# A change to a kernel

A Trainium2 kernel in Tile. Each change is traced through the code before it is run; then its result is given, and at the end why.

## The inputs

From the reference program:

~~~python
kernel_name = 'mk_adj_preln_d2_adj_512_1dd73d'
~~~

The reference program's inputs, by name, type and shape:

~~~text
x: float32 [128, 128, 512]
adj: float32 [128, 128, 128]
L0_gnn_W: float32 [8, 512, 64]
L0_gnn_b: float32 [8, 64]
L0_gnn_a_self: float32 [8, 64]
L0_gnn_a_neigh: float32 [8, 64]
L1_gnn_W1: float32 [1024, 512]
L1_gnn_b1: float32 [1024]
L1_gnn_gamma: float32 [1024]
L1_gnn_beta: float32 [1024]
L1_gnn_W2: float32 [512, 1024]
L1_gnn_b2: float32 [512]
~~~

## The kernel

This version passes the check below.

~~~python
from contextlib import ExitStack
import concourse.bass as bass
import concourse.tile as tile
from concourse import mybir
from concourse.masks import make_identity
from concourse._compat import with_exitstack
F32 = mybir.dt.float32
AF = mybir.ActivationFunctionType
ALU = mybir.AluOpType
AX = mybir.AxisListType
P = 128
B = 32
NB = P // B
EPS = 1e-5
NEG_BIG = 1e10
SLOPE = 0.2
TINY = 1e-37
G = 2
STEP = 22.4
DIRECT = 4
class Order:
    def __init__(self):
        self.todo = []
    def at(self, place, fn, *args):
        self.todo.append((place, len(self.todo), fn, args))
    def issue(self):
        for _, _, fn, args in sorted(self.todo, key=lambda t: t[:2]):
            fn(*args)
@with_exitstack
def gat_then_hypergraph_kernel(
    ctx: ExitStack,
    tc: tile.TileContext,
    x: bass.AP,
    adj: bass.AP,
    w0: bass.AP,
    b0: bass.AP,
    a_self: bass.AP,
    a_neigh: bass.AP,
    w1t: bass.AP,
    b1: bass.AP,
    gamma: bass.AP,
    beta: bass.AP,
    w2t: bass.AP,
    b2: bass.AP,
    out: bass.AP,
):
    nc = tc.nc
    N, C, F = x.shape
    H, _, U = w0.shape
    DH = w1t.shape[1]
    KF = F // P
    KH = DH // P
    HB = H // 2
    FB = HB * U
    QH = H // 4
    E = 2 * HB
    U1 = U + 1
    const = ctx.enter_context(tc.tile_pool(name="const", bufs=1))
    io = ctx.enter_context(tc.tile_pool(name="io", bufs=8))
    wk = ctx.enter_context(tc.tile_pool(name="wk", bufs=2))
    dr = ctx.enter_context(tc.tile_pool(name="dr", bufs=2, space=bass.MemoryType.DRAM))
    gp = ctx.enter_context(tc.tile_pool(name="gp", bufs=2))
    sm = ctx.enter_context(tc.tile_pool(name="sm", bufs=4))
    ps = ctx.enter_context(tc.tile_pool(name="ps", bufs=4, space=bass.MemoryType.PSUM))
    pa = ctx.enter_context(tc.tile_pool(name="pa", bufs=1, space=bass.MemoryType.PSUM))
    ctx.enter_context(tc.manual_schedule())
    def psum(name):
        return ps.tile([P, 512], F32, tag="ps", name=name)
    def psum4(name):
        return pa.tile([P, 4, 512], F32, tag="pa", name=name)
    ident = const.tile([P, P], F32, name="ident")
    make_identity(nc, ident)
    neghalf = const.tile([P, 1], F32, name="neghalf")
    nc.gpsimd.memset(neghalf, -0.5)
    S = [dict() for _ in range(N)]
    SP = [dict() for _ in range(N // G)]
    def load_x(n):
        S[n]["xt"] = io.tile([P, F], F32, tag="xt", name=f"xt_{n}")
        nc.sync.dma_start(S[n]["xt"], x[n])
    def load_adj(g):
        s = SP[g]
        s["at"] = gp.tile([P, G, P], F32, tag="at", name=f"at_{g}")
        nc.sync.dma_start(s["at"], adj[g * G : (g + 1) * G].rearrange("n c e -> c n e"))
        s["w"] = gp.tile([P, G, P], F32, tag="w", name=f"w_{g}")
        nc.sync.dma_start(s["w"], adj[g * G : (g + 1) * G, 0, :].partition_broadcast(P))
    load_x(0)
    ROWS = (a_self, a_neigh, b0, b1, b2)
    rows = const.tile([1, 4 * F + DH], F32, name="rows")
    gb = const.tile([2 * KH, P], F32, name="gb")
    at_row = 0
    row_of = []
    for v in ROWS:
        flat = v.rearrange("h u -> (h u)") if len(v.shape) == 2 else v
        width = flat.shape[0]
        nc.scalar.dma_start(rows[:, at_row : at_row + width], flat.unsqueeze(0))
        row_of.append(at_row)
        at_row += width
    load_adj(0)
    w0_sb = const.tile([P, KF, 2, FB + E], F32, name="w0_sb")
    w1_sb = const.tile([P, KF, DH], F32, name="w1_sb")
    w2_sb = const.tile([P, KH, F], F32, name="w2_sb")
    def load_w0(k):
        for b in range(2):
            nc.sync.dma_start(
                w0_sb[:, k, b, 0:FB].rearrange("p (h u) -> p h u", h=HB),
                w0[b * HB : (b + 1) * HB, k * P : (k + 1) * P, :].rearrange(
                    "h p u -> p h u"
                ),
            )
    def load_w1():
        nc.sync.dma_start(w1_sb, w1t.rearrange("(k p) h -> p k h", p=P))
    def load_w2():
        nc.sync.dma_start(gb[0:KH], gamma.rearrange("(k p) -> k p", p=P))
        nc.sync.dma_start(gb[KH : 2 * KH], beta.rearrange("(k p) -> k p", p=P))
        nc.sync.dma_start(w2_sb, w2t.rearrange("(k p) o -> p k o", p=P))
    ones = const.tile([1, P], F32, name="ones")
    nc.vector.memset(ones, 1.0)
    b0_bc = const.tile([P, F], F32, name="b0_bc")
    b1_bc = const.tile([P, DH], F32, name="b1_bc")
    b2_bc = const.tile([P, F], F32, name="b2_bc")
    bw_bc = const.tile([P, F], F32, name="bw_bc")
    gbT = const.tile([P, 2 * KH], F32, name="gbT")
    gmean = const.tile([P, KH], F32, name="gmean")
    a_bc = [psum(f"a_bc_{t}") for t in range(2)]
    an_bc = wk.tile([P, F], F32, tag="h1", name="an_bc")
    def spread(out, at):
        nc.tensor.matmul(out, ones, rows[:, at : at + F], start=True, stop=True)
    def score_rows():
        for t in range(2):
            spread(a_bc[t], row_of[t])
        nc.scalar.copy(an_bc, a_bc[1])
    def score_weights(k):
        for t in range(2):
            prod = wk.tile([P, 2, FB], F32, tag=("v", "zT")[t], name=f"prod_{t}_{k}")
            (nc.vector, nc.gpsimd)[t].tensor_tensor(
                prod,
                w0_sb[:, k, :, 0:FB],
                (a_bc[0], an_bc)[t].rearrange("p (b c) -> p b c", b=2),
                ALU.mult,
            )
            nc.vector.tensor_reduce(
                w0_sb[:, k, :, FB + t * HB : FB + (t + 1) * HB],
                prod.rearrange("p b (h u) -> p b h u", u=U),
                AX.X,
                ALU.add,
            )
    def bias_rows(i, out):
        for q in range(out.shape[1] // F):
            t = psum(f"bias_{i}_{q}")
            spread(t, row_of[i] + q * F)
            nc.scalar.copy(out[:, q * F : (q + 1) * F], t)
    def turn_gb():
        t = psum("gb_ps")
        nc.tensor.transpose(t[:, 0 : 2 * KH], gb, ident[0 : 2 * KH, 0 : 2 * KH])
        nc.vector.tensor_copy(gbT, t[:, 0 : 2 * KH])
        nc.vector.tensor_scalar(gmean, gbT[:, 0:KH], 1.0 / DH, None, ALU.mult)
    EW = P + QH
    pads = []
    for i in range(2):
        pad = const.tile([P, 2 * EW], F32, name=f"pad_{i}")
        nc.vector.memset(pad, 0.0)
        nc.vector.memset(
            pad[:, 0:P].rearrange("p (q y) -> p q y", y=32)[:, :, QH : 2 * QH], 1.0
        )
        nc.vector.memset(
            pad[:, P : 2 * P].rearrange("p (q y) -> p q y", y=32)[:, :, 0:QH], 1.0
        )
        pads.append(pad)
    dh = const.tile([P, QH], F32, name="dh")
    iq = ident.rearrange("p (q y) -> p q y", y=32)
    for j in range(QH):
        nc.vector.tensor_reduce(
            dh[:, j : j + 1], iq[:, :, j : 2 * QH : QH], AX.XY, ALU.add
        )
    diag = const.tile([P, QH, P], F32, name="diag")
    nc.vector.tensor_copy(diag, dh.unsqueeze(2).to_broadcast([P, QH, P]))
    NF = 3
    feats = []
    for i in range(NF):
        t = const.tile([P, H, U1], F32, name=f"feats_{i}")
        nc.gpsimd.memset(t[:, :, U : U + 1], 1.0)
        feats.append(t)
    sw = {}
    def second_rows(key):
        sw[key] = psum(f"{key}_ps")
        col = gbT[:, KH : 2 * KH] if key == "bw" else gmean
        for k in range(KH):
            nc.tensor.matmul(
                sw[key],
                col[:, k : k + 1].to_broadcast([P, P]),
                w2_sb[:, k],
                start=(k == 0),
                stop=(k == KH - 1),
            )
        if key == "bw":
            nc.scalar.copy(bw_bc, sw["bw"])
    def second_weights():
        for k in range(KH):
            nc.vector.scalar_tensor_tensor(
                w2_sb[:, k], w2_sb[:, k], gbT[:, k : k + 1], sw["cm"], ALU.mult, ALU.subtract
            )
    def norm_stats(n, key, pieces):
        st = sm.tile([P, len(pieces), 6], F32, tag="st", name=f"st_{key}{n}")
        for j, piece in enumerate(pieces):
            nc.vector.bn_stats(st[:, j, :], piece)
        S[n]["st" + key] = st
    def norm_rstd(n, key):
        mv = sm.tile([P, 2], F32, tag="mv", name=f"mv_{key}{n}")
        nc.vector.bn_aggr(mv, S[n].pop("st" + key))
        ve = sm.tile([P, 1], F32, tag="ve", name=f"ve_{key}{n}")
        nc.gpsimd.tensor_scalar(ve, mv[:, 1:2], EPS, None, ALU.add)
        rstd = sm.tile([P, 1], F32, tag="rstd" + key, name=f"rstd_{key}{n}")
        nc.gpsimd.tensor_tensor(rstd, ve, neghalf, ALU.pow)
        S[n]["mv" + key], S[n]["rstd" + key] = mv, rstd
    def norm_relu(n, key, out, xt):
        mv, rstd = S[n].pop("mv" + key), S[n].pop("rstd" + key)
        nmr = sm.tile([P, 1], F32, tag="nmr" + key, name=f"nmr_{key}{n}")
        nc.gpsimd.tensor_scalar(nmr, mv[:, 0:1], -1.0, rstd, ALU.mult, ALU.mult)
        nc.scalar.activation(out, xt, AF.Relu, bias=nmr, scale=rstd)
    def blocks(n, rows):
        if n < DIRECT:
            return rows.rearrange("p (k b y) -> p k b y", b=NB, y=B)
        return rows.rearrange("p (b k y) -> p k b y", b=NB, y=B)
    def send(n, key, rows, k):
        S[n][key + "r"] = rows
        if n < DIRECT:
            return
        d = dr.tile([P, NB, k * B], F32, tag=key + "d", name=f"{key}d_{n}")
        S[n][key + "d"] = d
        nc.sync.dma_start(d, rows.rearrange("p (b c) -> p b c", b=NB))
    def fetch(n, key, k):
        if n < DIRECT:
            return
        d = S[n].pop(key + "d")
        m = wk.tile(
            [P, NB, k * B], F32, tag=key + "m", name=f"{key}m_{n}", bufs=2
        )
        S[n][key + "m"] = m
        for b in range(NB):
            nc.sync.dma_start(
                m[b * B : (b + 1) * B], d[:, b, :].rearrange("(a x) r -> x a r", x=B)
            )
    def turn(n, key, k, tag, bufs=2):
        rows = S[n].pop(key + "r")
        S[n][tag] = wk.tile([P, k, P], F32, tag=tag, name=f"{tag}_{n}", bufs=bufs)
        if n < DIRECT:
            for q in range(k // 4):
                t = psum(f"{key}t_{n}_{q}")
                for j in range(4):
                    at = (q * 4 + j) * P
                    nc.tensor.transpose(t[:, j * P : (j + 1) * P], rows[:, at : at + P], ident)
                half = S[n][tag][:, q * 4 : (q + 1) * 4, :].rearrange("p k c -> p (k c)")
                if q:
                    nc.scalar.copy(half, t)
                else:
                    nc.vector.tensor_copy(half, t)
            return
        nc.vector.transpose(
            S[n][tag].rearrange("p k (a x) -> p k a x", x=B),
            S[n].pop(key + "m").rearrange("p a (k y) -> p k a y", y=B),
        )
    def adj_masks(g):
        s = SP[g]
        s["neg"] = gp.tile([P, G, P], F32, tag="neg", name=f"neg_{g}")
        nc.gpsimd.tensor_scalar(s["neg"], s["at"], 1.0, NEG_BIG, ALU.subtract, ALU.mult)
        s["hm"] = gp.tile([P, G, P], F32, tag="hm", name=f"hm_{g}")
        nc.vector.tensor_scalar(s["hm"], s["at"], 0.0, None, ALU.not_equal)
        hw = s.pop("w")
        nc.vector.tensor_tensor(hw, s["hm"], hw, ALU.mult)
        deg = sm.tile([P, G], F32, tag="deg", name=f"deg_{g}")
        nc.vector.tensor_reduce(deg, hw, AX.X, ALU.add)
        pos = sm.tile([P, G], F32, tag="pos", name=f"pos_{g}")
        nc.vector.tensor_scalar(pos, deg, 0.0, None, ALU.is_gt)
        nc.vector.tensor_scalar(deg, deg, TINY, None, ALU.max)
        nc.vector.reciprocal(deg, deg)
        s["dn"] = gp.tile([P, G], F32, tag="dn", name=f"dn_{g}", bufs=8)
        nc.vector.tensor_tensor(s["dn"], deg, pos, ALU.mult)
    def adj_turn(g):
        s = SP[g]
        s["a_ps"] = psum(f"a_{g}")
        hm = s.pop("hm")
        for i in range(G):
            nc.tensor.transpose(s["a_ps"][:, i * P : (i + 1) * P], hm[:, i, :], ident)
    def adj_weigh(g):
        s = SP[g]
        a_v = s.pop("a_ps")[:, : G * P].rearrange("p (g c) -> p g c", g=G)
        s["hmT"] = gp.tile([P, G, P], F32, tag="hmT", name=f"hmT_{g}")
        nc.scalar.copy(s["hmT"], a_v)
        be = sm.tile([P, G], F32, tag="be", name=f"be_{g}")
        nc.vector.tensor_reduce(be, s["hmT"], AX.X, ALU.add)
        nc.vector.tensor_scalar(be, be, 1.0, None, ALU.max)
        nc.vector.reciprocal(be, be)
        s["hmb"] = gp.tile([P, G, P], F32, tag="hmb", name=f"hmb_{g}")
        for i in range(G):
            nc.vector.tensor_scalar(
                s["hmb"][:, i, :], s["hmT"][:, i, :], be[:, i : i + 1], None, ALU.mult
            )
    def adj_square(g):
        s = SP[g]
        s["k_ps"] = psum(f"k_{g}")
        hmT, hmb = s.pop("hmT"), s.pop("hmb")
        for i in range(G):
            nc.tensor.matmul(
                s["k_ps"][:, i * P : (i + 1) * P],
                hmT[:, i, :],
                hmb[:, i, :],
                start=True,
                stop=True,
            )
    def adj_keep(g):
        s = SP[g]
        s["kk"] = gp.tile([P, G, P], F32, tag="kk", name=f"kk_{g}", bufs=6)
        nc.scalar.copy(
            s["kk"].rearrange("p g c -> p (g c)"), s.pop("k_ps")[:, : G * P]
        )
    def relu_x(n):
        s = S[n]
        s["xn"] = wk.tile([P, F], F32, tag="xn", name=f"xn_{n}")
        norm_relu(
            n,
            "a",
            blocks(n, s["xn"]),
            s["xt"].rearrange("p (k b y) -> p k b y", k=KF, y=B),
        )
    def features(n):
        s = S[n]
        s["f"] = psum4(f"f_{n}")
        hT = s.pop("hT")
        for k in range(KF):
            for b in range(2):
                nc.tensor.matmul(
                    s["f"][:, b, 0 : FB + E],
                    hT[:, k, :],
                    w0_sb[:, k, b, :],
                    start=(k == 0),
                    stop=(k == KF - 1),
                )
    def keep_features(n):
        s = S[n]
        f = s.pop("f")
        pad = pads[n % 2]
        for t in range(2):
            nc.vector.tensor_copy(
                pad[:, t * EW : t * EW + P]
                .rearrange("p (b q y) -> p b q y", b=2, y=32)[:, :, :, 0:QH],
                f[:, 0:2, FB + t * HB : FB + (t + 1) * HB].rearrange(
                    "p b (q j) -> p b q j", j=QH
                ),
            )
        nc.vector.tensor_tensor(
            feats[n % NF].rearrange("p (b h) u -> p b h u", b=2)[:, :, :, 0:U],
            f[:, 0:2, 0:FB].rearrange("p b (h u) -> p b h u", u=U),
            b0_bc.rearrange("p (b h u) -> p b h u", b=2, u=U),
            ALU.add,
        )
    def turn_e(n):
        s = S[n]
        s["eT"] = psum(f"eT_{n}")
        pad = pads[n % 2]
        for t in range(2):
            nc.tensor.transpose(
                s["eT"][:, t * P : (t + 1) * P], pad[:, t * P : (t + 1) * P], ident
            )
    def keep_e(n):
        s = S[n]
        eT = s.pop("eT")
        s["lt"] = wk.tile([P, P], F32, tag="lt", bufs=1, name=f"lt_{n}")
        nc.scalar.copy(s["lt"], eT[:, 0:P])
        s["rt"] = wk.tile([P, QH, P], F32, tag="rt", bufs=1, name=f"rt_{n}")
        nc.vector.tensor_tensor(
            s["rt"], diag, eT[:, P : 2 * P].unsqueeze(1).to_broadcast([P, QH, P]), ALU.mult
        )
    def scores(n):
        s = S[n]
        s["d"] = psum4(f"d_{n}")
        lt, rt = s.pop("lt"), s.pop("rt")
        for q in range(4):
            rows = slice(32 * q, 32 * q + 2 * QH)
            nc.tensor.matmul(
                s["d"][:, q, 0 : QH * P],
                lt[rows, :],
                rt[rows].rearrange("k h j -> k (h j)"),
                start=True,
                stop=True,
            )
    def leaky(n):
        s = S[n]
        d = s.pop("d")[:, :, 0 : QH * P]
        s["sc"] = wk.tile([P, H, P], F32, tag="sc", name=f"sc_{n}")
        part = s["sc"].rearrange("p (q h) j -> p q (h j)", q=4)
        nc.scalar.mul(part, d, SLOPE)
        s["dp"] = d, part
    def leaky_max(n):
        d, part = S[n].pop("dp")
        nc.vector.tensor_tensor(part, d, part, ALU.max)
    def mask(n):
        s = S[n]
        neg = SP[n // G]["neg"][:, n % G : n % G + 1, :]
        nc.gpsimd.tensor_tensor(s["sc"], s["sc"], neg.to_broadcast([P, H, P]), ALU.add)
    def row_max(n):
        s = S[n]
        s["nmx"] = sm.tile([P, H], F32, tag="nmx", name=f"nmx_{n}")
        nc.vector.tensor_reduce(s["nmx"], s["sc"], AX.X, ALU.max, negate=True)
    def exps(n):
        s = S[n]
        nmx, sc = s.pop("nmx"), s.pop("sc")
        s["pp"] = wk.tile([P, H * P], F32, tag="pp", name=f"pp_{n}")
        for h in range(H):
            nc.scalar.activation(
                blocks(n, s["pp"])[:, h],
                sc[:, h, :].rearrange("p (b y) -> p b y", y=B),
                AF.Exp,
                bias=nmx[:, h : h + 1],
            )
    def attend(n):
        s = S[n]
        s["av"] = psum4(f"av_{n}")
        pT = s.pop("pT")
        for h in range(H):
            b, j = divmod(h, HB)
            nc.tensor.matmul(
                s["av"][:, b, j * U1 : (j + 1) * U1],
                pT[:, h, :],
                feats[n % NF][:, h, :],
                start=True,
                stop=True,
            )
    def add_attention(n):
        s = S[n]
        av = s.pop("av")[:, 0:2, 0 : HB * U1].rearrange("p b (h u) -> p b h u", u=U1)
        rsum = sm.tile([P, 2, HB], F32, tag="rsum", name=f"rsum_{n}")
        nc.vector.reciprocal(rsum, av[:, :, :, U])
        o = wk.tile([P, 2, HB, U], F32, tag="o", name=f"o_{n}", bufs=1)
        for b in range(2):
            nc.vector.scalar_tensor_tensor(
                o[:, b],
                av[:, b, :, 0:U],
                0.0,
                rsum[:, b, :].unsqueeze(2).to_broadcast([P, HB, U]),
                ALU.max,
                ALU.mult,
            )
        nc.gpsimd.tensor_tensor(
            s["xt"], s["xt"], o.rearrange("p b h u -> p (b h u)"), ALU.add
        )
    def relu_h(n):
        s = S[n]
        s["h1"] = wk.tile([P, F], F32, tag="h1", name=f"h1_{n}")
        norm_relu(n, "b", s["h1"], s["xt"])
    def first_conv(n):
        s = S[n]
        s["z"] = psum(f"z_{n}")
        for k in range(KF):
            nc.tensor.matmul(
                s["z"][:, k * P : (k + 1) * P],
                s["h1"][:, k * P : (k + 1) * P],
                SP[n // G]["kk"][:, n % G, :],
                start=True,
                stop=True,
            )
    def keep_z(n):
        s = S[n]
        s["zT"] = wk.tile([P, KF, P], F32, tag="zT", name=f"zT_{n}")
        nc.scalar.copy(s["zT"].rearrange("p k c -> p (k c)"), s.pop("z"))
    def residual(n):
        s = S[n]
        nc.gpsimd.tensor_tensor(s["xt"], s["xt"], s["h1"], ALU.add)
        nc.gpsimd.tensor_tensor(s["xt"], s["xt"], b2_bc, ALU.add)
    def hidden(n, q, part):
        s = S[n]
        if part == 0:
            s[f"u{q}"] = psum(f"u_{n}_{q}")
        for k in range(part * KF // 2, (part + 1) * KF // 2):
            nc.tensor.matmul(
                s[f"u{q}"],
                s["zT"][:, k, :],
                w1_sb[:, k, q * 512 : (q + 1) * 512],
                start=(k == 0),
                stop=(k == KF - 1),
            )
    def keep_hidden(n, q):
        s = S[n]
        cols = slice(q * 512, (q + 1) * 512)
        if q == 0:
            s["r"] = wk.tile([P, DH], F32, tag="r", name=f"r_{n}")
        a = wk.tile([P, 512], F32, tag="a", name=f"a_{n}_{q}")
        nc.vector.scalar_tensor_tensor(
            a,
            s.pop(f"u{q}"),
            SP[n // G]["dn"][:, n % G : n % G + 1],
            b1_bc[:, cols],
            ALU.mult,
            ALU.add,
        )
        nc.scalar.activation(
            blocks(n, s["r"])[:, q * 4 : (q + 1) * 4],
            a.rearrange("p (k b y) -> p k b y", k=4, y=B),
            AF.Relu,
        )
    def outward(n, ks):
        s = S[n]
        if 0 in ks:
            s["vp"] = psum(f"v_{n}")
        for k in ks:
            nc.tensor.matmul(
                s["vp"],
                s["rT"][:, k, :],
                w2_sb[:, k, :],
                start=(k == 0),
                stop=(k == KH - 1),
            )
    def keep_v(n):
        s = S[n]
        s["v"] = wk.tile([P, F], F32, tag="v", name=f"v_{n}")
        s.pop("mvc")
        nc.vector.scalar_tensor_tensor(
            s["v"], s.pop("vp"), s.pop("rstdc"), bw_bc, ALU.mult, ALU.add
        )
    def second_conv(n):
        s = S[n]
        s["y"] = psum(f"y_{n}")
        nc.tensor.matmul(
            s["y"], SP[n // G]["kk"][:, n % G, :], s.pop("v"), start=True, stop=True
        )
    def finish(n):
        s = S[n]
        nc.vector.scalar_tensor_tensor(
            s["xt"],
            s.pop("y"),
            SP[n // G]["dn"][:, n % G : n % G + 1],
            s["xt"],
            ALU.mult,
            ALU.add,
        )
        nc.sync.dma_start(out[n], s.pop("xt"))
    order = Order()
    order.at(-30, score_rows)
    for k in range(KF):
        order.at(-40 + k, load_w0, k)
        order.at(-12 + k, score_weights, k)
    order.at(-12, bias_rows, 2, b0_bc)
    order.at(45, turn_gb)
    order.at(2, load_w1)
    order.at(9.5, bias_rows, 3, b1_bc)
    order.at(9.6, bias_rows, 4, b2_bc)
    order.at(24, load_w2)
    order.at(50.1, second_rows, "bw")
    order.at(58.1, second_rows, "cm")
    order.at(59, second_weights)
    for n in range(N):
        t = n * STEP
        if n % G == 0:
            g = n // G
            if g:
                order.at(t - 41, load_adj, g)
            order.at(t - 19.2, adj_masks, g)
            order.at(t - 10.8, adj_turn, g)
            order.at(t - 3.5, adj_weigh, g)
            order.at(t + 11.6, adj_square, g)
            order.at(t + 12.1, adj_keep, g)
        if n > 0:
            order.at(t - 34, load_x, n)
        order.at(t - 22, lambda n: norm_stats(n, "a", [S[n]["xt"]]), n)
        order.at(t - 21.5, norm_rstd, n, "a")
        order.at(t - 15.3, relu_x, n)
        order.at(t - 14.3, lambda n: send(n, "x", S[n].pop("xn"), KF), n)
        order.at(t - 11.3, lambda n: fetch(n, "x", KF), n)
        order.at(t - 4.6, lambda n: turn(n, "x", KF, "hT"), n)
        order.at(t, features, n)
        order.at(t + 3.6, keep_features, n)
        order.at(t + 6.2, turn_e, n)
        order.at(t + 6.5, keep_e, n)
        order.at(t + 8.2, scores, n)
        order.at(t + 8.9, leaky, n)
        order.at(t + 10.0, leaky_max, n)
        order.at(t + 11.3, mask, n)
        order.at(t + 13.7, row_max, n)
        order.at(t + 15.0, exps, n)
        order.at(t + 17.7, lambda n: send(n, "p", S[n].pop("pp"), H), n)
        order.at(t + 20.6, lambda n: fetch(n, "p", H), n)
        t += STEP
        order.at(t + 8.4, lambda n: turn(n, "p", H, "pT"), n)
        order.at(t + 15, attend, n)
        order.at(t + 16.7, add_attention, n)
        order.at(t + 19.4, lambda n: norm_stats(n, "b", [S[n]["xt"]]), n)
        order.at(t + 20.2, norm_rstd, n, "b")
        order.at(t + 21.3, relu_h, n)
        t += STEP
        order.at(t - 0.2, residual, n)
        order.at(t + 3.6, first_conv, n)
        order.at(t + 4.5, keep_z, n)
        order.at(t + 6.4, hidden, n, 0, 0)
        order.at(t + 8.8, hidden, n, 0, 1)
        order.at(t + 10.5, keep_hidden, n, 0)
        order.at(t + 12.0, hidden, n, 1, 0)
        order.at(t + 13.5, hidden, n, 1, 1)
        order.at(t + 15.2, keep_hidden, n, 1)
        order.at(t + 18.4, lambda n: send(n, "r", S[n]["r"], KH), n)
        order.at(
            t + 17.1,
            lambda n: norm_stats(
                n,
                "c",
                [S[n]["r"][:, q * 512 : (q + 1) * 512] for q in range(2)],
            ),
            n,
        )
        order.at(t + 18, norm_rstd, n, "c")
        order.at(t + 21.5, lambda n: fetch(n, "r", KH), n)
        t += STEP
        order.at(t + 12.6, lambda n: turn(n, "r", KH, "rT", 3), n)
        order.at(t + 17, outward, n, range(6))
        t += STEP
        order.at(t + 4.4, outward, n, range(6, KH))
        order.at(t + 7.2, keep_v, n)
        order.at(t + 11.0, second_conv, n)
        order.at(t + 12.0, finish, n)
    order.issue()
def kernel(**inputs):
    import numpy as np
    import concourse.bacc as bacc
    from concourse.bass_utils import run_bass_kernel_spmd
    nc = bacc.Bacc("TRN2", target_bir_lowering=False, num_devices=1)
    given = [
        ("x", inputs["x"]),
        ("adj", inputs["adj"]),
        ("w0", inputs["L0_gnn_W"]),
        ("b0", inputs["L0_gnn_b"]),
        ("a_self", inputs["L0_gnn_a_self"]),
        ("a_neigh", inputs["L0_gnn_a_neigh"]),
        ("w1t", np.asarray(inputs["L1_gnn_W1"]).T),
        ("b1", inputs["L1_gnn_b1"]),
        ("gamma", inputs["L1_gnn_gamma"]),
        ("beta", inputs["L1_gnn_beta"]),
        ("w2t", np.asarray(inputs["L1_gnn_W2"]).T),
        ("b2", inputs["L1_gnn_b2"]),
    ]
    arrays, args = {}, []
    for name, a in given:
        a = np.ascontiguousarray(a)
        arrays[f"in_{name}"] = a
        args.append(
            nc.dram_tensor(
                f"in_{name}", a.shape, mybir.dt.from_np(a.dtype), kind="ExternalInput"
            ).ap()
        )
    out = nc.dram_tensor("out_0", arrays["in_x"].shape, F32, kind="ExternalOutput").ap()
    with tile.TileContext(nc) as tc:
        gat_then_hypergraph_kernel(tc, *args, out)
    r = run_bass_kernel_spmd(nc, [arrays], core_ids=[0])
    return r.results[0]["out_0"]
~~~

## The check

Each version is built for the chip and then run in the instruction-level simulator with its race detector on. The run must end, and the outputs must be finite and agree with the reference within bounds. A version can fail by a data race, a semaphore race, a deadlock, NaN or inf, wrong values, a read of memory that it has not written, or a refusal by the build. The simulator fills memory that was never written with NaN and refuses most reads of bytes that still belong to an earlier tile. Tile gives a tile its slot at its first write; tiles of one tag take their slots in the order in which the code first writes them, while other ready work may be reordered; a deadlock over slots is found when the kernel is built. The race detector takes semaphore waits and drains, with what follows from them, as order. Queue order serves between TensorE's matmuls and transposes, except in the row-tile case below; on another engine it does not order a compute instruction's write after an earlier compute instruction's read, whatever the distance. It also counts as data races, when nothing orders them, two engines on one PSUM bank and 32-partition quadrant, reads included; two matmuls from different row tiles of one tiling mode into one bank and quadrant; and two Pool instructions in which different Q7 cores both read or both write the same 16 partitions, the cores being counted from each operand's start partition. A wait on an engine's compute instruction covers its earlier compute instructions. Most reads of SBUF or PSUM bytes last written under another tensor's name are refused, padding included.

## Change 1, to the kernel above

~~~diff
--- before.py
+++ after.py
@@ -16,7 +16,7 @@
 SLOPE = 0.2
 TINY = 1e-37
 G = 2
-STEP = 22.4
+STEP = 21.3
 DIRECT = 4
 class Order:
     def __init__(self):
@@ -53,15 +53,18 @@
     HB = H // 2
     FB = HB * U
     QH = H // 4
+    KP = KH // 2
+    FV = F // 2
     E = 2 * HB
     U1 = U + 1
     const = ctx.enter_context(tc.tile_pool(name="const", bufs=1))
-    io = ctx.enter_context(tc.tile_pool(name="io", bufs=8))
+    io = ctx.enter_context(tc.tile_pool(name="io", bufs=10))
     wk = ctx.enter_context(tc.tile_pool(name="wk", bufs=2))
     dr = ctx.enter_context(tc.tile_pool(name="dr", bufs=2, space=bass.MemoryType.DRAM))
     gp = ctx.enter_context(tc.tile_pool(name="gp", bufs=2))
     sm = ctx.enter_context(tc.tile_pool(name="sm", bufs=4))
-    ps = ctx.enter_context(tc.tile_pool(name="ps", bufs=4, space=bass.MemoryType.PSUM))
+    ps = ctx.enter_context(tc.tile_pool(name="ps", bufs=2, space=bass.MemoryType.PSUM))
+    pv = ctx.enter_context(tc.tile_pool(name="pv", bufs=1, space=bass.MemoryType.PSUM))
     pa = ctx.enter_context(tc.tile_pool(name="pa", bufs=1, space=bass.MemoryType.PSUM))
     ctx.enter_context(tc.manual_schedule())
     def psum(name):
@@ -84,17 +87,20 @@
         s["w"] = gp.tile([P, G, P], F32, tag="w", name=f"w_{g}")
         nc.sync.dma_start(s["w"], adj[g * G : (g + 1) * G, 0, :].partition_broadcast(P))
     load_x(0)
-    ROWS = (a_self, a_neigh, b0, b1, b2)
-    rows = const.tile([1, 4 * F + DH], F32, name="rows")
+    t1, t2, t4 = (const.tile([P, KP, FV], F32, name=f"w2_t{i}") for i in (1, 2, 4))
     gb = const.tile([2 * KH, P], F32, name="gb")
-    at_row = 0
-    row_of = []
-    for v in ROWS:
+    rows = {}
+    for key, v, tile_, at in (
+        ("a_self", a_self, t1, 0),
+        ("a_neigh", a_neigh, t1, F),
+        ("b0", b0, t2, 0),
+        ("b2", b2, t2, F),
+        ("b1", b1, t4, 0),
+    ):
         flat = v.rearrange("h u -> (h u)") if len(v.shape) == 2 else v
-        width = flat.shape[0]
-        nc.scalar.dma_start(rows[:, at_row : at_row + width], flat.unsqueeze(0))
-        row_of.append(at_row)
-        at_row += width
+        row = tile_[0:1].rearrange("o k c -> o (k c)")
+        rows[key] = row[:, at : at + flat.shape[0]]
+        nc.scalar.dma_start(rows[key], flat.unsqueeze(0))
     load_adj(0)
     w0_sb = const.tile([P, KF, 2, FB + E], F32, name="w0_sb")
     w1_sb = const.tile([P, KF, DH], F32, name="w1_sb")
@@ -121,17 +127,18 @@
     bw_bc = const.tile([P, F], F32, name="bw_bc")
     gbT = const.tile([P, 2 * KH], F32, name="gbT")
     gmean = const.tile([P, KH], F32, name="gmean")
-    a_bc = [psum(f"a_bc_{t}") for t in range(2)]
+    a_ps = psum4("a_bc")
+    a_bc = [a_ps[:, t] for t in range(2)]
     an_bc = wk.tile([P, F], F32, tag="h1", name="an_bc")
-    def spread(out, at):
-        nc.tensor.matmul(out, ones, rows[:, at : at + F], start=True, stop=True)
+    def spread(out, row):
+        nc.tensor.matmul(out, ones, row, start=True, stop=True)
     def score_rows():
-        for t in range(2):
-            spread(a_bc[t], row_of[t])
+        spread(a_bc[0], rows["a_self"])
+        spread(a_bc[1], rows["a_neigh"])
         nc.scalar.copy(an_bc, a_bc[1])
     def score_weights(k):
         for t in range(2):
-            prod = wk.tile([P, 2, FB], F32, tag=("v", "zT")[t], name=f"prod_{t}_{k}")
+            prod = wk.tile([P, 2, FB], F32, tag=("xn", "zT")[t], name=f"prod_{t}_{k}")
             (nc.vector, nc.gpsimd)[t].tensor_tensor(
                 prod,
                 w0_sb[:, k, :, 0:FB],
@@ -144,10 +151,10 @@
                 AX.X,
                 ALU.add,
             )
-    def bias_rows(i, out):
+    def bias_rows(key, out):
         for q in range(out.shape[1] // F):
-            t = psum(f"bias_{i}_{q}")
-            spread(t, row_of[i] + q * F)
+            t = psum(f"{key}_{q}")
+            spread(t, rows[key][:, q * F : (q + 1) * F])
             nc.scalar.copy(out[:, q * F : (q + 1) * F], t)
     def turn_gb():
         t = psum("gb_ps")
@@ -199,6 +206,16 @@
             nc.vector.scalar_tensor_tensor(
                 w2_sb[:, k], w2_sb[:, k], gbT[:, k : k + 1], sw["cm"], ALU.mult, ALU.subtract
             )
+    W2 = {
+        (i, j): w2_sb[:, i * KP : (i + 1) * KP, j * FV : (j + 1) * FV]
+        for i in range(2)
+        for j in range(2)
+    }
+    def block_weights():
+        nc.gpsimd.tensor_tensor(t1, W2[0, 1], W2[0, 0], ALU.subtract)
+        nc.gpsimd.tensor_tensor(t2, W2[1, 1], t1, ALU.subtract)
+        nc.gpsimd.tensor_tensor(W2[0, 1], W2[1, 1], W2[0, 1], ALU.subtract)
+        nc.gpsimd.tensor_tensor(t4, W2[1, 0], t2, ALU.subtract)
     def norm_stats(n, key, pieces):
         st = sm.tile([P, len(pieces), 6], F32, tag="st", name=f"st_{key}{n}")
         for j, piece in enumerate(pieces):
@@ -233,7 +250,7 @@
             return
         d = S[n].pop(key + "d")
         m = wk.tile(
-            [P, NB, k * B], F32, tag=key + "m", name=f"{key}m_{n}", bufs=2
+            [P, NB, k * B], F32, tag=key + "m", name=f"{key}m_{n}", bufs=1 + (key == "x")
         )
         S[n][key + "m"] = m
         for b in range(NB):
@@ -281,11 +298,13 @@
         hm = s.pop("hm")
         for i in range(G):
             nc.tensor.transpose(s["a_ps"][:, i * P : (i + 1) * P], hm[:, i, :], ident)
-    def adj_weigh(g):
+    def adj_hold(g):
         s = SP[g]
         a_v = s.pop("a_ps")[:, : G * P].rearrange("p (g c) -> p g c", g=G)
         s["hmT"] = gp.tile([P, G, P], F32, tag="hmT", name=f"hmT_{g}")
         nc.scalar.copy(s["hmT"], a_v)
+    def adj_weigh(g):
+        s = SP[g]
         be = sm.tile([P, G], F32, tag="be", name=f"be_{g}")
         nc.vector.tensor_reduce(be, s["hmT"], AX.X, ALU.add)
         nc.vector.tensor_scalar(be, be, 1.0, None, ALU.max)
@@ -404,7 +423,7 @@
     def exps(n):
         s = S[n]
         nmx, sc = s.pop("nmx"), s.pop("sc")
-        s["pp"] = wk.tile([P, H * P], F32, tag="pp", name=f"pp_{n}")
+        s["pp"] = wk.tile([P, H * P], F32, tag="pp", name=f"pp_{n}", bufs=1)
         for h in range(H):
             nc.scalar.activation(
                 blocks(n, s["pp"])[:, h],
@@ -497,25 +516,75 @@
             a.rearrange("p (k b y) -> p k b y", k=4, y=B),
             AF.Relu,
         )
-    def outward(n, ks):
-        s = S[n]
-        if 0 in ks:
-            s["vp"] = psum(f"v_{n}")
-        for k in ks:
+    def sums(g, i):
+        a, b, p = S[g * G], S[g * G + 1], SP[g]
+        p[f"s{i}"] = wk.tile([P, KP, P], F32, tag=f"s{i}", name=f"s{i}_{g}", bufs=1)
+        a0, a1 = a["rT"][:, 0:KP], a["rT"][:, KP:KH]
+        b0, b1 = b["rT"][:, 0:KP], b["rT"][:, KP:KH]
+        x, y, op = {
+            1: (b0, b1, ALU.add),
+            2: (p.get("s1"), a0, ALU.subtract),
+            3: (a0, b0, ALU.subtract),
+            4: (a1, p.get("s2"), ALU.subtract),
+        }[i]
+        nc.gpsimd.tensor_tensor(p[f"s{i}"], x, y, op)
+    def product(g, i):
+        a, b, p = S[g * G], S[g * G + 1], SP[g]
+        left, right, bank = {
+            1: (a["rT"][:, 0:KP], W2[0, 0], "x"),
+            2: (a["rT"][:, KP:KH], W2[1, 0], "x"),
+            3: (p.get("s4"), W2[1, 1], "z"),
+            4: (b["rT"][:, KP:KH], t4, "y"),
+            5: (p.get("s1"), t1, "z"),
+            6: (p.get("s2"), t2, "y"),
+            7: (p.get("s3"), W2[0, 1], "y"),
+        }[i]
+        first = i in (1, 5, 6)
+        if first:
+            tag = "vy" if bank == "y" else "vx"
+            p[bank] = pv.tile([P, 512], F32, tag=tag, name=f"v{bank}_{g}")
+        for k in range(KP):
             nc.tensor.matmul(
-                s["vp"],
-                s["rT"][:, k, :],
-                w2_sb[:, k, :],
-                start=(k == 0),
-                stop=(k == KH - 1),
-            )
-    def keep_v(n):
-        s = S[n]
-        s["v"] = wk.tile([P, F], F32, tag="v", name=f"v_{n}")
-        s.pop("mvc")
+                p[bank][:, 0:FV],
+                left[:, k, :],
+                right[:, k, :],
+                start=(first and k == 0),
+                stop=(k == KP - 1),
+                skip_group_check=not first,
+            )
+    def temp(g, key):
+        SP[g][key] = wk.tile([P, FV], F32, tag=key, name=f"{key}_{g}", bufs=1)
+        return SP[g][key]
+    def keep_p1(g):
+        p = SP[g]
+        for i in range(G):
+            n = g * G + i
+            S[n].pop("mvc")
+            one = temp(g, f"one{i}")
+            nc.scalar.activation(one, p["x"][:, 0:FV], AF.Copy, scale=S[n]["rstdc"])
+        for key, i, j in (("a1", 0, 1), ("b1", 1, 1), ("b0", 1, 0)):
+            nc.gpsimd.tensor_tensor(
+                temp(g, key), p[f"one{i}"], bw_bc[:, j * FV : (j + 1) * FV], ALU.add
+            )
+    def meet(g, i, bank, out, other):
         nc.vector.scalar_tensor_tensor(
-            s["v"], s.pop("vp"), s.pop("rstdc"), bw_bc, ALU.mult, ALU.add
-        )
+            out, SP[g][bank][:, 0:FV], S[g * G + i]["rstdc"], other, ALU.mult, ALU.add
+        )
+    def new_v(n):
+        S[n]["v"] = wk.tile([P, F], F32, tag="v", name=f"v_{n}")
+    def keep_p2(g):
+        new_v(g * G)
+        meet(g, 0, "x", S[g * G]["v"][:, 0:FV], bw_bc[:, 0:FV])
+    def keep_p6(g):
+        meet(g, 0, "y", temp(g, "u2"), SP[g]["a1"])
+    def keep_p7(g):
+        meet(g, 1, "y", temp(g, "u3"), SP[g]["b1"])
+        new_v(g * G + 1)
+        meet(g, 1, "z", S[g * G + 1]["v"][:, FV:F], SP[g]["u3"])
+    def keep_p3(g):
+        meet(g, 0, "z", S[g * G]["v"][:, FV:F], SP[g]["u2"])
+    def keep_p4(g):
+        meet(g, 1, "y", S[g * G + 1]["v"][:, 0:FV], SP[g]["b0"])
     def second_conv(n):
         s = S[n]
         s["y"] = psum(f"y_{n}")
@@ -533,71 +602,74 @@
             ALU.add,
         )
         nc.sync.dma_start(out[n], s.pop("xt"))
+    KEEP = {1: keep_p1, 2: keep_p2, 3: keep_p3, 4: keep_p4, 6: keep_p6, 7: keep_p7}
     order = Order()
     order.at(-30, score_rows)
     for k in range(KF):
         order.at(-40 + k, load_w0, k)
         order.at(-12 + k, score_weights, k)
-    order.at(-12, bias_rows, 2, b0_bc)
+    order.at(-12, bias_rows, "b0", b0_bc)
     order.at(45, turn_gb)
     order.at(2, load_w1)
-    order.at(9.5, bias_rows, 3, b1_bc)
-    order.at(9.6, bias_rows, 4, b2_bc)
+    order.at(9.5, bias_rows, "b1", b1_bc)
+    order.at(9.6, bias_rows, "b2", b2_bc)
     order.at(24, load_w2)
     order.at(50.1, second_rows, "bw")
-    order.at(58.1, second_rows, "cm")
-    order.at(59, second_weights)
+    order.at(60.6, second_rows, "cm")
+    order.at(60.7, second_weights)
+    order.at(60.8, block_weights)
     for n in range(N):
         t = n * STEP
         if n % G == 0:
             g = n // G
             if g:
-                order.at(t - 41, load_adj, g)
-            order.at(t - 19.2, adj_masks, g)
-            order.at(t - 10.8, adj_turn, g)
-            order.at(t - 3.5, adj_weigh, g)
-            order.at(t + 11.6, adj_square, g)
-            order.at(t + 12.1, adj_keep, g)
+                order.at(t - 38, load_adj, g)
+            order.at(t - STEP + 5.8, adj_masks, g)
+            order.at(t - STEP + 8.0, adj_turn, g)
+            order.at(t - STEP + 8.1, adj_hold, g)
+            order.at(t - 2.5, adj_weigh, g)
+            order.at(t + 8.0, adj_square, g)
+            order.at(t + 8.1, adj_keep, g)
         if n > 0:
-            order.at(t - 34, load_x, n)
-        order.at(t - 22, lambda n: norm_stats(n, "a", [S[n]["xt"]]), n)
-        order.at(t - 21.5, norm_rstd, n, "a")
-        order.at(t - 15.3, relu_x, n)
-        order.at(t - 14.3, lambda n: send(n, "x", S[n].pop("xn"), KF), n)
-        order.at(t - 11.3, lambda n: fetch(n, "x", KF), n)
-        order.at(t - 4.6, lambda n: turn(n, "x", KF, "hT"), n)
+            order.at(t - 32, load_x, n)
+        order.at(t - 20, lambda n: norm_stats(n, "a", [S[n]["xt"]]), n)
+        order.at(t - 19.5, norm_rstd, n, "a")
+        order.at(t - 16.5, relu_x, n)
+        order.at(t - 15.5, lambda n: send(n, "x", S[n].pop("xn"), KF), n)
+        order.at(t - 12.5, lambda n: fetch(n, "x", KF), n)
+        order.at(t - 5.0, lambda n: turn(n, "x", KF, "hT"), n)
         order.at(t, features, n)
         order.at(t + 3.6, keep_features, n)
-        order.at(t + 6.2, turn_e, n)
-        order.at(t + 6.5, keep_e, n)
-        order.at(t + 8.2, scores, n)
-        order.at(t + 8.9, leaky, n)
-        order.at(t + 10.0, leaky_max, n)
-        order.at(t + 11.3, mask, n)
-        order.at(t + 13.7, row_max, n)
-        order.at(t + 15.0, exps, n)
-        order.at(t + 17.7, lambda n: send(n, "p", S[n].pop("pp"), H), n)
-        order.at(t + 20.6, lambda n: fetch(n, "p", H), n)
+        order.at(t + 4.45, turn_e, n)
+        order.at(t + 5.4, keep_e, n)
+        order.at(t + 7.3, scores, n)
+        order.at(t + 8.0, leaky, n)
+        order.at(t + 9.2, leaky_max, n)
+        order.at(t + 10.5, mask, n)
+        order.at(t + 13.0, row_max, n)
+        order.at(t + 14.3, exps, n)
+        order.at(t + 17.0, lambda n: send(n, "p", S[n].pop("pp"), H), n)
+        order.at(t + 20.0, lambda n: fetch(n, "p", H), n)
         t += STEP
-        order.at(t + 8.4, lambda n: turn(n, "p", H, "pT"), n)
-        order.at(t + 15, attend, n)
-        order.at(t + 16.7, add_attention, n)
-        order.at(t + 19.4, lambda n: norm_stats(n, "b", [S[n]["xt"]]), n)
-        order.at(t + 20.2, norm_rstd, n, "b")
-        order.at(t + 21.3, relu_h, n)
+        order.at(t + (4.4 if n < DIRECT else 7.8), lambda n: turn(n, "p", H, "pT"), n)
+        order.at(t + 17.0, attend, n)
+        order.at(t + 18.8, add_attention, n)
         t += STEP
-        order.at(t - 0.2, residual, n)
-        order.at(t + 3.6, first_conv, n)
-        order.at(t + 4.5, keep_z, n)
-        order.at(t + 6.4, hidden, n, 0, 0)
-        order.at(t + 8.8, hidden, n, 0, 1)
-        order.at(t + 10.5, keep_hidden, n, 0)
-        order.at(t + 12.0, hidden, n, 1, 0)
+        order.at(t - 0.2, lambda n: norm_stats(n, "b", [S[n]["xt"]]), n)
+        order.at(t + 0.7, norm_rstd, n, "b")
+        order.at(t + 2.0, relu_h, n)
+        order.at(t + 2.3, residual, n)
+        order.at(t + 6.4, first_conv, n)
+        order.at(t + 7.3, keep_z, n)
+        order.at(t + 9.9, hidden, n, 0, 0)
+        order.at(t + 10.0, hidden, n, 0, 1)
+        order.at(t + 13.8, keep_hidden, n, 0)
+        order.at(t + 13.4, hidden, n, 1, 0)
         order.at(t + 13.5, hidden, n, 1, 1)
-        order.at(t + 15.2, keep_hidden, n, 1)
-        order.at(t + 18.4, lambda n: send(n, "r", S[n]["r"], KH), n)
+        order.at(t + 17.1, keep_hidden, n, 1)
+        order.at(t + 18.7, lambda n: send(n, "r", S[n]["r"], KH), n)
         order.at(
-            t + 17.1,
+            t + 19.9,
             lambda n: norm_stats(
                 n,
                 "c",
@@ -605,16 +677,33 @@
             ),
             n,
         )
-        order.at(t + 18, norm_rstd, n, "c")
-        order.at(t + 21.5, lambda n: fetch(n, "r", KH), n)
         t += STEP
-        order.at(t + 12.6, lambda n: turn(n, "r", KH, "rT", 3), n)
-        order.at(t + 17, outward, n, range(6))
-        t += STEP
-        order.at(t + 4.4, outward, n, range(6, KH))
-        order.at(t + 7.2, keep_v, n)
-        order.at(t + 11.0, second_conv, n)
-        order.at(t + 12.0, finish, n)
+        order.at(t + 1.5, norm_rstd, n, "c")
+        order.at(t + 0.6, lambda n: fetch(n, "r", KH), n)
+        order.at(
+            t + (8.2 if n < DIRECT else 11.4), lambda n: turn(n, "r", KH, "rT", 3), n
+        )
+        if n % G == G - 1:
+            g = n // G
+            t += STEP
+            for i, place in ((1, 4.8), (2, 4.9), (3, 7), (4, 7.1)):
+                order.at(t + place, sums, g, i)
+            for i, place, keep in (
+                (1, 4.7, 6.5),
+                (2, 18.7, 20.3),
+                (6, 20.4, STEP + 0.8),
+                (5, STEP + 4.7, None),
+                (7, STEP + 8.3, STEP + 10.5),
+                (3, STEP + 18.7, STEP + 20.3),
+                (4, STEP + 20.4, STEP * 2 + 0.8),
+            ):
+                order.at(t + place, product, g, i)
+                if keep:
+                    order.at(t + keep, KEEP[i], g)
+            for i in range(G):
+                m = t + (2 + i) * STEP
+                order.at(m + 3.58, second_conv, g * G + i)
+                order.at(m + 4.6, finish, g * G + i)
     order.issue()
 def kernel(**inputs):
     import numpy as np
~~~

### Trace

Step 1. Hunks in order.
- `STEP` goes from 22.4 to 21.3, which moves the later samples' places.
- `KP`=4 and `FV`=256 are new. `io` goes 8→10 and `ps` 4→2. The new pool `pv` has tags vx and vy.
- `rows` leaves its own tile for partition 0 of t1, t2 and t4.
- `a_bc` moves to a psum4 tile, and prod_0 moves to tag xn.
- `bias_rows` is keyed by name, and `block_weights` is new.
- pm, rm and pp drop to one buffer. `adj_weigh` is split by `adj_hold`.
- `outward`/`keep_v` give way to `sums`, `product` and the keeps.
- Most of the places are rewritten.

Step 2. Algebra. Let A11,A12 = a0,a1 and A21,A22 = b0,b1.
- Left sums: s1=b0+b1, s2=s1-a0, s3=a0-b0, s4=a1-s2.
- Right sums: t1=W01-W00, t2=W11-t1, W01 becomes W11-W01, and t4=W10-t2. The third instruction overwrites W2[0,1] only after t1 has read it, and nothing later needs the old value.
- Output a, left half: bank x = P1+P2, scaled by ra, plus bw.
- u2 = ra·P6 + (ra·P1+bw). Output a, right half = ra(P5+P3)+u2, which is P1+P6+P5+P3.
- u3 = rb(P6+P7)+(rb·P1+bw). Output b, right half adds rb·P5.
- Output b, left half = rb(P6+P7+P4)+rb·P1+bw. P4 uses the negated t4, so the plus sign is right.

Is P1 shared between samples with different rstd? `keep_p1` makes one0 and one1 separately, each with its own scale. The values are right.

Step 3. Does bank z hold only P5 when `keep_p7` reads it? With T=(2g+5)·21.3, product 5 is at T+26.0, keep_p7 at T+31.8 and product 3 at T+40.0. It does. Likewise y holds P6 at 22.1, P6+P7 at 31.8 and all three at 43.4.

Step 4. Accumulate bits. Products 2, 3, 4 and 7 use `start=False` on columns 0:256 that products 1, 5 and 6 started. The Trainium skill's PSUM page says that engine reads and `last_mm` leave the bits alone, so the later matmuls add. No other matmul enters these banks meanwhile: x is finished at 20.3, z starts at 26.0 and is finished at 41.6, and the next x comes at 47.3. y ends at 43.4 and the next one starts at 63.0.

Step 5. PSUM space: ps 2 + pv 2 + pa 4 = 8 banks. It is exactly full.

Step 6. Can two ps slots deadlock? The holds modulo 21.3 are:
- y 3.58–4.6 and eT 4.45–5.4: two held.
- z 6.4–7.3; a or k 8.0–8.1; direct rT at 8.2, immediate.
- u0 9.9–13.8 and u1 13.4–17.1: two held.
- Direct hT at 16.3 is immediate, beside u1 only.
- Direct pT at 4.4 ends before y first exists (7·21.3).
- One-offs: -12, 9.5 and 9.6 immediate. gb 45 is mod 2.4, bw 50.1 is mod 7.5 and cm 60.6–60.7 is mod 18.

There are never three.

Step 7. pa, one slot: a_bc runs -30 to -9, f 0–3.6, d 7.3–9.2, av 17.0–18.8, and the next f is at 21.3. They are disjoint.

Step 8. SBUF lifetimes against slots.
- xt: -32 to 7·21.3+4.6, which is 185.7 against 213.
- rT, 3 slots: a direct b tile runs from 8.2 to two periods +20.4, about 54.8 against 63.9.
- rstdc, 4 slots: the even sample is written at (n+3)s+1.5 and last read at (n+6)s+20.3. The fifth is written at (n+7)s+1.5, after it. The odd one ends at (n+6)s+0.8.
- v, 2 slots: v_a from T+20.3 to T+46.18, and the next v_a at T+62.9. v_b from T+31.8 to T+67.48, and its successor at T+74.4.
- s4 is last read at T+40.0 and b0 at T+43.4. Their next writes are after T+47.
- pp, 1 slot: 14.3 to 25.7 direct, next write at 35.6. pm: 20.0 to 29.1, next 41.3. rm: 0.6 to 11.4.
- neg spans 47.3 against 85.2. kk ends before 12 periods. feats spans 34.7 against 63.9.

All are closed by issue order.

Step 9. Tag xn has two slots. xn_0 is written at -16.5 and, being direct, read by `turn` at -5.0. Meanwhile prod_0_0 to prod_0_3 are written at -12 to -9. Does prod_0_1 need the slot of xn_0? Slots come from a free pool, and prod_0_0's reduce is issued before prod_0_1, so its slot is free. Strict rotation would make prod_0_1 wait for `turn` at -5.0, so a little doubt stays.

Step 10. Space. The shapes are printed with the inputs: F=512, DH=1024 and H=8. Bytes per partition, rounded to 32:
- const 74816 (t1, t2, t4 12288; w0 8448; w1 and w2 32768; feats 6240; the rest smaller);
- io 20480;
- wk 96768 (s1–s4 8192 and seven temps 7168 included);
- gp 18688;
- sm 1792.

The total is 212544. The limit is about 212,800. It fits by about 300 bytes, if `make_identity` takes no tile here; its body is not printed.

Step 11. Rows in t1, t2, t4. a_self and a_neigh fill t1's 1024 elements, b0 and b2 fill t2, b1 fills t4. Their last reads are at -30, 9.6 and 9.5, while `block_weights` overwrites at 60.8. Each read follows a DMA to the same tensor name. The first product at about 111 comes after all blocks are fully written. `load_w2` at 24 and `second_weights` at 60.7 precede.

Step 12. Operand legality. The Pool instructions (`sums`, `block_weights`, a1/b1/b0) touch SBUF only. `meet` has one PSUM tensor. ACT Copy with a [P,1] scale reads PSUM and writes SBUF; the ScalarE page allows per-partition scales, though it gives no specific word for Copy. All Pool operands start at partition 0, so each core keeps its own partitions.

Step 13. Collisions and order. keep_p1 on ACT and product 2 on PE share bank x, and keep_p7 reads y and z. Tile tracks same-bank pairs within each tile, so waits are placed. Row-tiled `scores` still writes one bank per row tile. The reordered b statistics (-0.2, 0.7, 2.0, 2.3) follow add_attention at -2.5 and keep residual after relu_h. adj_hold sets hmT before adj_weigh.

Step 14. Weighing. No certain fault was found. The riskiest new access is the resumed accumulation in bank x after the ACT read, closed by `start=(first and k == 0)` on untouched bits. Remaining doubts are the margin of about 300 bytes and the xn slot choice. The forecast is a pass.

Verdict before the run: it passes the check (chance of passing: 82 in 100).

### Result

The version passed the check.

## Why change 1 passed

A near version deadlocked:

~~~text
DeadlockException: Deadlock detected!
Tile xt_3_0_550 (needed by I-551, InstMatmult from kernel.py::268) is waiting for a slot of tag 'ps' of pool 'ps' (bufs=2); all of that tag's slots are held by cm_ps_540, u_0_1_522.
If the tiles on a line above must be live at the same time, raise bufs= for their tag or give some of them another tag.
  line 737, in kernel: with tile.TileContext(nc) as tc:
~~~

From that version to this one:

~~~diff
--- before.py
+++ after.py
@@ -616,7 +616,7 @@
     order.at(24, load_w2)
     order.at(50.1, second_rows, "bw")
-    order.at(58.1, second_rows, "cm")
-    order.at(59, second_weights)
-    order.at(60, block_weights)
+    order.at(60.6, second_rows, "cm")
+    order.at(60.7, second_weights)
+    order.at(60.8, block_weights)
     for n in range(N):
         t = n * STEP
~~~

The tightest place is tag `ps`, cut to `bufs=2`. `u_0_1` is first written at 2·21.3+13.4 = 56.0 and released by `keep_hidden` at 59.7. The direct `turn` of sample 3 writes `xt_3_0` at 63.9-5.0 = 58.9.

In the near version `second_rows, "cm"` stood at 58.1 and its reader `second_weights` at 59. At 58.9 both slots were therefore held, by the two tiles the message names: `cm_ps_540` and `u_0_1_522`. I-551, the matmul-type instruction that first writes `xt_3_0_550`, needed a third. Both releasing reads are VectorE instructions written behind VectorE's own copy of `xt_3_0`, and `manual_schedule` keeps that order, so no slot could free.

This version writes cm at 60.6 and reads it at 60.7. That is after the transposes at 58.9, which meet only `u_0_1`, and after its release at 59.7. It is also before sample 3's next `ps` tile at 63.9+4.45 = 68.35, and before sample 1's z at 63.9+6.4 = 70.3.

The rule, from the message and the written order that `manual_schedule` keeps on each engine, is that a tile's first write cannot get a slot when every slot of its tag is held by a tile whose last reader is written, on its engine, behind work that waits for that first write. `block_weights` at 60.8 still precedes the first product at 111.2.

On a chip. No chip run of this version is shown, and a pass in the simulator leaves that open.

The trace in hindsight. Step 6 decided it: it listed the holds modulo 21.3, placed cm at 18.0 and the direct hT at 16.3 "beside u1 only", and found never three. The recount agrees.

The byte sum 212544 and the lifetimes in steps 3, 7 and 8 recount as written.

Step 9's doubt over the two `xn` slots is settled: the build accepted them. Step 10 rested on the unprinted body of `make_identity`; the pass shows that the build found space, not the exact sum. Step 14 named the resumed accumulation in bank x as riskiest, while the near version broke on `ps` slots, which step 6 had closed.

To carry over. When a PSUM tag shared by repeating and one-off work is cut to two slots, place each one-off tile's first write and last read among the absolute places of every other user, including paths taken only for early samples such as `n < DIRECT`.
